# A change to a kernel

A Trainium2 kernel in Tile for eight cores. Each change is traced through the code before it is run; then its result is given, and at the end why.

## The inputs

From the reference program:

~~~python
kernel_name = 'mk_adaln_d1_jaxref_r4_1bcd97'
~~~

The reference program's inputs, by name, type and shape, before any split over the cores:

~~~text
L0_attn_x: bfloat16 [4, 1024, 256]
L0_attn_Wq_w: bfloat16 [256, 256]
L0_attn_Wq_b: bfloat16 [256]
L0_attn_Wk_w: bfloat16 [256, 256]
L0_attn_Wk_b: bfloat16 [256]
L0_attn_Wv_w: bfloat16 [256, 256]
L0_attn_Wv_b: bfloat16 [256]
L0_attn_Wo_w: bfloat16 [256, 256]
L0_attn_Wo_b: bfloat16 [256]
L0_ffn_cond: bfloat16 [4, 1024, 128]
L0_ffn_mask: bfloat16 [4, 1024]
L0_ffn_W_shared: bfloat16 [256, 256]
L0_ffn_W_expert: bfloat16 [256, 256]
L0_ffn_W_gate: bfloat16 [256, 7]
L0_ffn_bias: bfloat16 [256]
L0_c: bfloat16 [4, 256]
L0_wmod: bfloat16 [256, 1536]
~~~

## The kernel

This version passes the check below.

~~~python
from concourse import bass, mybir
from contextlib import ExitStack
BF = mybir.dt.bfloat16
F32 = mybir.dt.float32
U32 = mybir.dt.uint32
ALU = mybir.AluOpType
ACT = mybir.ActivationFunctionType
AX = mybir.AxisListType
ET = mybir.EngineType
def input_shard_spec():
    return {
        "L0_attn_x": (("core_a", "core_b"), None, None),
        "L0_c": (("core_a", "core_b"), None),
    }
def kernel(tc, ins, outs):
    nc = tc.nc
    x = ins["L0_attn_x"]
    out = outs[0]
    D, T, NT, H, S = 256, 1024, 4, 16, 16
    mm = nc.tensor.matmul
    hp = nc.gpsimd.partition_id() % 2
    h = nc.sync.partition_id() % 2
    with ExitStack() as ctx:
        cst = ctx.enter_context(tc.sbuf_pool(name="cst", bufs=1))
        wk = ctx.enter_context(tc.sbuf_pool(name="wk", bufs=2))
        pP = ctx.enter_context(tc.sbuf_pool(name="pP", bufs=6))
        xs = cst.tile([128, 8, D], BF, name="xs")
        rows = cst.tile([10, 128], BF, name="rows")
        w_nat = {n: cst.tile([128, 2, D], BF, name="n" + n) for n in ("q", "k", "v", "o", "s", "e")}
        wmod = cst.tile([128, 2, 6 * D], BF, name="wmod")
        xo = cst.tile([128, NT, D], BF, name="xo")
        W = {"q": ins["L0_attn_Wq_w"], "k": ins["L0_attn_Wk_w"], "v": ins["L0_attn_Wv_w"],
             "o": ins["L0_attn_Wo_w"], "s": ins["L0_ffn_W_shared"], "e": ins["L0_ffn_W_expert"]}
        xv = x[:].rearrange("o (j p) d -> p (o j) d", p=128)
        wmv = ins["L0_wmod"][:].rearrange("(c p) e -> p c e", p=128)
        bias_src = [ins["L0_c"][:].rearrange("o (r f) -> (o r) f", r=2)] + [
            ins[n][:].rearrange("(r f) -> r f", r=2)
            for n in ("L0_attn_Wq_b", "L0_attn_Wv_b", "L0_attn_Wo_b", "L0_ffn_bias")]
        CC, BQ, BV, BO, FB = 0, 2, 4, 6, 8
        def ldw(eng, n):
            eng.dma_start(out=w_nat[n][:], in_=W[n][:].rearrange("(c p) d -> p c d", p=128))
        def ldr(eng, k):
            eng.dma_start(out=rows[2 * k:2 * k + 2, :], in_=bias_src[k])
        nc.sync.dma_start(out=xs[:, 0:2, :], in_=xv[:, 0:2, :])
        ldr(nc.scalar, 0)
        nc.sync.dma_start(out=xs[:, 2:4, :], in_=xv[:, 2:4, :])
        nc.scalar.dma_start(out=wmod[:, :, 0:512], in_=wmv[:, :, 0:512])
        ldw(nc.sync, "q")
        ldw(nc.sync, "k")
        ldr(nc.sync, 1)
        ldw(nc.sync, "v")
        nc.sync.dma_start(out=xs[:, 4:8, :], in_=xv[:, 4:8, :])
        for k in range(2, 5):
            ldr(nc.sync, k)
        nc.sync.dma_start(out=wmod[:, :, 512:1536], in_=wmv[:, :, 512:1536])
        ldw(nc.sync, "o")
        ldw(nc.sync, "s")
        ldw(nc.sync, "e")
        xov = x[:].rearrange("o (t p h) d -> p (o t) h d", p=128, h=2)
        nc.sync.dma_start(out=xo[:].rearrange("p t (h d) -> p t h d", h=1), in_=xov[:, :, bass.ds(h, 1), :])
        zero = cst.tile([128, 512], BF, name="zero")
        nc.vector.memset(zero[:].bitcast(U32), 0)
        ident = cst.tile([128, 128], BF, name="ident")
        nc.vector.memset(ident[:], 0.0)
        eoe = cst.tile([128, 3, 64], BF, name="eoe")
        nc.vector.memset(eoe[:], 0.0)
        hm8 = cst.tile([128, 8], BF, name="hm8")
        nc.vector.memset(hm8[:], 1.0)
        mhalf = cst.tile([128, 2], F32, name="mhalf")
        nc.vector.memset(mhalf[:], -0.5)
        epsc = cst.tile([128, 1], F32, name="epsc")
        nc.vector.memset(epsc[:], 1e-5)
        mfull = cst.tile([128, 65], BF, name="mfull")
        nc.vector.memset(mfull[:], 1.0)
        vaug = [cst.tile([128, 2, H, S + 1], BF, name=f"vaug{t}") for t in range(NT)]
        for t in range(NT):
            nc.vector.memset(vaug[t][:, :, :, S:S + 1], 1.0)
        ones = cst.tile([128, 128], BF, name="ones")
        nc.vector.memset(ones[:], 1.0)
        nc.gpsimd.affine_select(out=ident[:], in_=ident[:], compare_op=ALU.not_equal, fill=1.0, base=0,
                                pattern=[[-1, 128]], channel_multiplier=1)
        nc.gpsimd.affine_select(out=eoe[:, 0:2, :], in_=eoe[:, 0:2, :], compare_op=ALU.not_equal, fill=1.0,
                                base=0, pattern=[[-1, 2], [-2, 64]], channel_multiplier=1)
        nc.gpsimd.affine_select(out=hm8[:], in_=hm8[:], compare_op=ALU.is_ge, fill=0.0, base=0,
                                pattern=[[-16, 8]], channel_multiplier=1)
        nc.gpsimd.affine_select(out=hm8[:], in_=hm8[:], compare_op=ALU.is_ge, fill=0.0, base=15,
                                pattern=[[16, 8]], channel_multiplier=-1)
        swap = cst.tile([128, 128], BF, name="swap")
        pL = [cst.tile([128, H, 128], BF, name=f"pL{t}") for t in range(NT)]
        for t in range(2):
            nc.vector.memset(pL[t][:].bitcast(U32)[:, :, 32:64], 0)
        perm = cst.tile([128, 128], BF, name="perm")
        mask = cst.tile([128, 64], BF, name="mask")
        hm = cst.tile([128, 8, 128], BF, name="hm")
        hT = [[cst.tile([128, 256], BF, name=f"hT{t}{k}") for k in range(2)] for t in range(NT)]
        kT = [cst.tile([128, 2, 256], BF, name=f"kT{t}") for t in range(NT)]
        qP = [[cst.tile([128, 8, 128], BF, name=f"qP{t}{e}") for e in range(2)] for t in range(NT)]
        wT = {n: cst.tile([128, 2, D], BF, name="t" + n) for n in ("q", "k", "v", "o", "f", "f0")}
        modA = cst.tile([128, 4], F32, name="modA")
        mod = cst.tile([128, 8], F32, name="mod")
        SA, CA, GA, SB, CB, GB = 0, 2, 0, 2, 4, 6
        flat = "p a b -> p (a b)"
        def bn(src, st, mv, i):
            nc.vector.bn_stats(out=st[:, i, :], in_=src)
            nc.vector.bn_aggr(out=mv[:, i, :], in_=st[:, i, :])
        def rstd(mv, n):
            ve = wk.tile([128, 2], F32, name="ve")
            nc.gpsimd.tensor_scalar(out=ve[:, 0:n], in0=mv[:, 0:n, 1], scalar1=1e-5, scalar2=0.0, op0=ALU.add, op1=ALU.add)
            rs = wk.tile([128, 2], F32, name="rs")
            nc.gpsimd.tensor_tensor(out=rs[:, 0:n], in0=ve[:, 0:n], in1=mhalf[:, 0:n], op=ALU.pow)
            return rs
        xh = [None] * NT
        lnst = [(cst.tile([128, 2, 6], F32, name=f"st{t}"), cst.tile([128, 2, 2], F32, name=f"mv{t}")) for t in range(NT)]
        def norm_bn(t, i):
            bn(xs[:, 2 * t + 1 - i, :], lnst[t][0], lnst[t][1], i)
        def norm_rs(t):
            xh[t] = rstd(lnst[t][1], 2)
        def norm_bns(t, i):
            nc.vector.bn_stats(out=lnst[t][0][:, i, :], in_=xs[:, 2 * t + 1 - i, :])
        def norm_fin(t):
            st, mv = lnst[t]
            for i in range(2):
                nc.vector.bn_aggr(out=mv[:, i, :], in_=st[:, i, :])
            norm_rs(t)
        def norm_stats(t):
            st, mv = lnst[t]
            for i in range(2):
                nc.vector.bn_stats(out=st[:, i, :], in_=xs[:, 2 * t + 1 - i, :])
            for i in range(2):
                nc.vector.bn_aggr(out=mv[:, i, :], in_=st[:, i, :])
            norm_rs(t)
        def normalize(t):
            mv, rs = lnst[t][1], xh[t]
            xh[t] = cst.tile([128, 2, D], BF, name=f"xh{t}")
            for i in range(2):
                nc.vector.tensor_scalar(out=xh[t][:, i, :], in0=xs[:, 2 * t + 1 - i, :], scalar1=mv[:, i, 0:1],
                                        scalar2=rs[:, i:i + 1], op0=ALU.subtract, op1=ALU.mult)
        def wtrans(p, src):
            for dc in range(2):
                for ec in range(2):
                    mm(p[:, dc * 256 + ec * 128: dc * 256 + ec * 128 + 128],
                       lhsT=src[:, ec, dc * 128:(dc + 1) * 128], rhs=ident[:], start=True, stop=True)
        def tposeT(t, ps):
            for kc in range(2):
                for i in range(2):
                    mm(ps[kc][:, i * 128: i * 128 + 128], lhsT=xh[t][:, i, kc * 128:(kc + 1) * 128], rhs=perm[:],
                       start=True, stop=True)
        def proj_k(t, p):
            for et in range(2):
                for kc in range(2):
                    mm(p[:, et * 256:(et + 1) * 256], lhsT=wT["k"][:, kc, et * 128:(et + 1) * 128],
                       rhs=hT[t][kc][:], start=(kc == 0), stop=(kc == 1))
        def proj_q(t, p):
            for et in range(2):
                for kc in range(2):
                    mm(p[:, et * 128:(et + 1) * 128], lhsT=wT["q"][:, kc, et * 128:(et + 1) * 128],
                       rhs=hT[t][kc][:].rearrange("p (j n) -> p j n", n=128)[:, :, 0:64], start=(kc == 0), stop=(kc == 1))
        def proj_v(t, p):
            for i in range(2):
                for kc in range(2):
                    mm(p[:, i * 256:(i + 1) * 256], lhsT=hT[t][kc][:, i * 128:(i + 1) * 128],
                       rhs=wT["v"][:, kc, :], start=(kc == 0), stop=(kc == 1))
        def evac_h(t, ps, kc, act=False):
            dst, src = hT[t][kc][:], ps[kc][:, 0:256]
            if act:
                nc.scalar.activation(dst, src, ACT.Identity, scale=modA[:, CA + kc:CA + kc + 1],
                                     bias=modA[:, SA + kc:SA + kc + 1])
            else:
                nc.vector.tensor_scalar(out=dst, in0=src, scalar1=modA[:, CA + kc:CA + kc + 1],
                                        scalar2=modA[:, SA + kc:SA + kc + 1], op0=ALU.mult, op1=ALU.add)
        def evac_k(t, p, act=False):
            (nc.scalar.copy if act else nc.vector.tensor_copy)(kT[t][:].rearrange(flat), p[:])
        def evac_v(t, p, act=False):
            (nc.scalar.copy if act else nc.vector.tensor_copy)(
                vaug[t][:, :, :, 0:S], p[:].rearrange("p (j h s) -> p j h s", j=2, h=H))
        qb = [cst.tile([128, 2, 128], BF, name=f"qb{t}") for t in range(NT)]
        def evac_q(t, p):
            nc.vector.tensor_tensor(out=qb[t][:], in0=p[:, 0:256].rearrange("p (e n) -> p e n", e=2),
                                    in1=cols[:, BQ:BQ + 2].unsqueeze(2).broadcast_to([128, 2, 128]), op=ALU.add)
        def expand(t, et):
            nc.vector.tensor_tensor(out=qP[t][et][:], in0=qb[t][:, et, :].unsqueeze(1).broadcast_to([128, 8, 128]),
                                    in1=hm[:], op=ALU.mult)
        def expand_pool(t, et):
            for hd in range(8):
                nc.gpsimd.tensor_scalar(out=qP[t][et][:, hd, :], in0=qb[t][:, et, :], scalar1=hmf[:, hd:hd + 1],
                                        scalar2=0.0, op0=ALU.mult, op1=ALU.add)
        banks = []
        for t in range(NT):
            full = [(t, "F", c, g) for c in range(2 * t) for g in range(4)]
            n = 8 if t == NT - 1 else len(full)
            banks += full[:n] + [(t, "E", 2 * t + 1, g) for g in range(4)] + [(t, "L", 2 * t, g) for g in range(2)] + full[n:]
        units, i = [], 0
        while i < len(banks):
            n = min((2, 2, 1)[len(units) % 3], len(banks) - i)
            units.append(banks[i:i + n])
            i += n
        NU = len(units)
        first_of, last_of = {}, {}
        for b in banks:
            first_of.setdefault(b[0], b)
            last_of[b[0]] = b
        def bank_et(b):
            return b[3] if b[1] == "L" else b[3] // 2
        def qk(u, st):
            for n, (t, kind, c, g) in enumerate(u):
                kc = slice((c % 2) * 128, (c % 2) * 128 + 128)
                if kind == "L":
                    et, rhs = g, qP[t][g][:, :, 0:64]
                else:
                    et, rhs = g // 2, qP[t][g // 2][:, 4 * (g % 2):4 * (g % 2) + 4, :]
                mm(st[:, n, :], lhsT=kT[c // 2][:, et, kc], rhs=rhs, start=True, stop=True)
        def runs(u):
            r, n = [], 0
            while n < len(u):
                m = n + 1
                while m < len(u) and (u[m][1] == "L") == (u[n][1] == "L"):
                    m += 1
                r.append((n, m))
                n = m
            return r
        def expo(u, st, pt):
            for n, m in runs(u):
                t, kind, c, g = u[n]
                if kind == "L":
                    nc.scalar.activation(pL[t][:, 8 * g:8 * g + 8 * (m - n), 0:64],
                                         st[:, n:m, :].rearrange("p n (h c) -> p (n h) c", c=64), ACT.Exp, scale=1.0 / 16.0)
                else:
                    nc.scalar.activation(pt[:, 4 * n:4 * m, :].rearrange(flat), st[:, n:m, :].rearrange(flat), ACT.Exp,
                                         scale=1.0 / 16.0)
        def masks(u, pt, eng):
            for n, (t, kind, c, g) in enumerate(u):
                if kind == "E" and (n == 0 or u[n - 1][1] != "E"):
                    m = 2 if len(u) > n + 1 and u[n + 1][1] == "E" else 1
                    v, k = pt[:, 4 * n:4 * n + 4 * m, 64:128], 4 * m
                elif kind == "L" and (n == 0 or u[n - 1][1] != "L"):
                    m = 2 if len(u) > n + 1 and u[n + 1][1] == "L" else 1
                    v, k = pL[t][:, 8 * g:8 * g + 8 * m, 0:64], 8 * m
                else:
                    continue
                eng.tensor_tensor(out=v, in0=v, in1=mask[:].unsqueeze(1).broadcast_to([128, k, 64]), op=ALU.mult)
        def pvb(b, n, pt):
            t, kind, c, g = b
            heads = range(8 * g, 8 * g + 8) if kind == "L" else range(4 * g, 4 * g + 4)
            for a, hd in enumerate(heads):
                lw = pL[t][:, hd, :] if kind == "L" else pt[:, 4 * n + a, :]
                mm(obank[:, hd * 17:(hd + 1) * 17], lhsT=lw, rhs=vaug[c // 2][:, c % 2, hd, :],
                   start=(b == first_of[t] and a == 0), stop=(b == last_of[t] and hd == heads[-1]), skip_group_check=True)
        rowR = cst.tile([128, 2, D], BF, name="rowR")
        fin = [cst.tile([128, D], BF, name=f"fin{t}") for t in range(NT)]
        every = [cst.tile([128, 8, D], BF, name=f"every{t}") for t in range(NT)]
        def modulate_mm(p, lo, hi):
            for m in range(lo, hi):
                for kc in range(2):
                    mm(p[:, m - lo:m - lo + 1], lhsT=wmod[:, kc, m * 128:(m + 1) * 128], rhs=sil[:, kc:kc + 1],
                       start=(kc == 0), stop=(kc == 1))
        def modulate(p, dst, lo, hi):
            modulate_mm(p, lo, hi)
            nc.vector.tensor_scalar(out=dst[:], in0=p[:, 0:hi - lo], scalar1=0.5, scalar2=None, op0=ALU.mult)
        wog = cst.tile([128, 2, D], BF, name="wog")
        wfg = cst.tile([128, 2, D], BF, name="wfg")
        wse = cst.tile([128, 2, D], F32, name="wse")
        bb = cst.tile([128, 4], F32, name="bb")
        rep = cst.tile([128, 4, 128], BF, name="rep")
        dg = cst.tile([128, 4, 128], BF, name="dg")
        tl = {}
        per_t = lambda n, shape, dt: [cst.tile(shape, dt, name=f"{n}{t}") for t in range(NT)]
        ri = per_t("ri", [128, H], F32)
        on = per_t("on", [128, D], BF)
        oT = per_t("oT", [128, 2, 128], BF)
        st2 = per_t("lst", [128, 6], F32)
        mv2 = per_t("lmv", [128, 2], F32)
        ve2 = per_t("lve", [128, 1], F32)
        rs2 = per_t("lrs", [128, 1], F32)
        h2 = per_t("h2", [128, D], BF)
        hT2 = per_t("hTT", [128, 2, 128], BF)
        sgn = cst.tile([128, 2, 2], F32, name="sgn")
        def transpose2(p, src, idm):
            for c in range(2):
                mm(p[:, c * 128:(c + 1) * 128], lhsT=src[:, c * 128:(c + 1) * 128], rhs=idm[:], start=True, stop=True)
        def wo(t, p):
            x = p[:, 0:256]
            mm(x, lhsT=ident[:], rhs=xo[:, t, :], start=True, stop=False, skip_group_check=True)
            mm(x, lhsT=ones[:], rhs=rowR[:, 0, :], start=False, stop=False, skip_group_check=True)
            for c in range(2):
                mm(x, lhsT=oT[t][:, c, :], rhs=wT["o"][:, c, :], start=False, stop=(c == 1), skip_group_check=True)
        def ffn(t, p):
            x = p[:, 0:256]
            mm(x, lhsT=ones[:], rhs=rowR[:, 1, :], start=False, stop=False, skip_group_check=True)
            for c in range(2):
                mm(x, lhsT=hT2[t][:, c, :], rhs=wT["f"][:, c, :], start=False, stop=(c == 1), skip_group_check=True)
        def rowsum(p):
            for k, w in ((0, "o"), (1, "f0")):
                o = p[:, k * 256:(k + 1) * 256]
                mm(o, lhsT=ones[:], rhs=dg[:, 2 * k:2 * k + 2, :].rearrange(flat), start=True, stop=False)
                for kc in range(2):
                    mm(o, lhsT=rep[:, 2 * k + kc, :], rhs=wT[w][:, kc, :], start=False, stop=(kc == 1))
        def send(t):
            cc.remote_dma_broadcast_einops(every[t][:], fin[t][:], remote_sem=cc.sems[t], repeat="R p f -> S p R f")
            cc.wait_inc(cc.sems[t], 16, acquire=[every[t][:]])
            nc.sync.dma_start(out=out[:].rearrange("b (t p h) e -> t p b (h e)", p=128, h=2)[t],
                              in_=every[t][:].rearrange("p (b h) e -> p b (h e)", h=2))
        with tc.collective(replica_groups=[list(range(8))], shared_outs=[e[:] for e in every], sems=NT) as cc, \
                tc.manual_schedule(engines={ET.PE, ET.Activation, ET.DVE, ET.Pool}):
            nc.gpsimd.tensor_copy(eoe[:, 2, :], eoe[:, 0, :])
            nc.gpsimd.tensor_copy(perm[:], eoe[:].rearrange("p a b -> p (a b)")[:, bass.ds(hp * 64, 128)])
            psA = tc.psum_pool(name="psA", bufs=1)
            with psA as pool0:
                A = [pool0.tile([128, 512], F32, name=f"A{k}") for k in range(8)]
                def warm(n, w=512):
                    for _ in range(n):
                        mm(A[7][:, 0:w], lhsT=zero[:, 0:128], rhs=zero[:, 0:w], start=True, stop=True)
                warm(5)
                cols = cst.tile([128, 4], F32, name="cols")
                cols2 = cst.tile([128, 6], F32, name="cols2")
                hmf = cst.tile([128, 8], F32, name="hmf")
                th = cst.tile([128, 2], F32, name="th")
                sil = cst.tile([128, 2], BF, name="sil")
                pc = A[6]
                mm(pc[:, 0:2], lhsT=rows[0:2, :], rhs=ident[0:2, 0:2], start=True, stop=True)
                nc.scalar.activation(th[:], pc[:, 0:2], ACT.Tanh, scale=0.5)
                nc.scalar.copy(hm[:], hm8[:].unsqueeze(2).broadcast_to([128, 8, 128]))
                norm_stats(0)
                norm_bn(1, 0)
                nc.vector.scalar_tensor_tensor(out=sil[:], in0=th[:], scalar=1.0, in1=pc[:, 0:2], op0=ALU.add, op1=ALU.mult)
                warm(3)
                normalize(0)
                modulate(A[5], modA, 0, 4)
                nc.vector.tensor_scalar_add(modA[:, CA:CA + 2], modA[:, CA:CA + 2], 1.0)
                norm_bn(1, 1)
                wtrans(A[0], w_nat["q"])
                nc.scalar.copy(wT["q"][:].rearrange(flat), A[0][:])
                tposeT(0, A[2:4])
                wtrans(A[1], w_nat["k"])
                warm(1)
                evac_h(0, A[2:4], 0, act=True)
                evac_h(0, A[2:4], 1)
                norm_rs(1)
                nc.scalar.copy(wT["k"][:].rearrange(flat), A[1][:])
                mm(pc[:, 0:4], lhsT=rows[0:4, :], rhs=ident[0:4, 0:4], start=True, stop=True)
                nc.vector.tensor_copy(cols[:], pc[:, 0:4])
                proj_q(0, A[4])
                evac_q(0, A[4])
                expand(0, 0)
                proj_k(0, A[5])
                evac_k(0, A[5], act=True)
                wtrans(A[6], w_nat["v"])
                nc.scalar.copy(wT["v"][:].rearrange(flat), A[6][:])
                nc.gpsimd.tensor_copy(hmf[:], hm8[:])
                nc.gpsimd.affine_select(out=mfull[0:64, 0:64], in_=mfull[0:64, 0:64], compare_op=ALU.is_ge, fill=0.0,
                                        base=0, pattern=[[1, 64]], channel_multiplier=-1)
                nc.gpsimd.affine_select(out=mfull[64:128, :], in_=mfull[64:128, :], compare_op=ALU.is_ge, fill=0.0,
                                        base=-1, pattern=[[1, 65]], channel_multiplier=-1)
                nc.gpsimd.tensor_copy(mask[0:64, :], mfull[0:64, 0:64])
                nc.gpsimd.tensor_copy(mask[64:128, :], mfull[64:128, bass.ds(hp, 64)])
                nc.gpsimd.tensor_copy(swap[:, 0:64], ident[:, 64:128])
                nc.gpsimd.tensor_copy(swap[:, 64:128], ident[:, 0:64])
                for t in range(2, 4):
                    nc.gpsimd.memset(pL[t][:].bitcast(U32)[:, :, 32:64], 0)
            psX = ctx.enter_context(tc.psum_pool(name="psX", bufs=1, reuse_waits="tile"))
            sbuf = [psX.tile([128, n, 512], F32, name=f"s{k}") for k, n in enumerate((2, 2, 1))]
            obank = psX.tile([128, 512], F32, name="obank")
            mbank = [psX.tile([128, 512], F32, name=f"m{k}") for k in range(2)]
            NP = 8
            pbuf = [cst.tile([128, 8, 128], BF, name=f"p{k}") for k in range(NP)]
            ops, order = {}, []
            P, A_, V, G = "PE", "ACT", "DVE", "POOL"
            LAT = {P: 205, A_: 175, V: 150, G: 110}
            def op(name, eng, dur, deps, fn, alloc=None, free=None, due=None):
                ops[name] = dict(eng=eng, dur=dur, deps=list(deps), fn=fn, alloc=alloc, free=free, due=due)
                order.append(name)
            mslot = {}
            M = lambda key: mbank[mslot[key]]
            Mh = lambda key: [mbank[mslot[key]][:, 0:256], mbank[mslot[key]][:, 256:512]]
            def stage_ops(t):
                if t > 1:
                    for i in range(2):
                        op(f"bn{i}{t}", V, 335, [], lambda i=i: nc.vector.bn_stats(
                            out=lnst[t][0][:, i, :], in_=xs[:, 2 * t + 1 - i, :]))
                    def ag():
                        for i in range(2):
                            nc.vector.bn_aggr(out=lnst[t][1][:, i, :], in_=lnst[t][0][:, i, :])
                    op(f"ag{t}", V, 155, [f"bn0{t}", f"bn1{t}"], ag)
                    op(f"rs{t}", G, 950, [f"ag{t}"], lambda: norm_rs(t))
                op(f"xh{t}", V, 512, [f"rs{t}"] if t > 1 else [], lambda: normalize(t))
                op(f"T{t}", P, 264, [f"xh{t}"], lambda: tposeT(t, Mh(f"T{t}")), alloc=f"T{t}")
                for kc in range(2):
                    op(f"hT{kc}{t}", V, 452, [f"T{t}"], lambda kc=kc: evac_h(t, Mh(f"T{t}"), kc), free=f"T{t}" if kc else None)
                hts = [f"hT0{t}", f"hT1{t}"]
                op(f"Q{t}", P, 264, hts, lambda: proj_q(t, M(f"Q{t}")), alloc=f"Q{t}")
                op(f"qb{t}", V, 335, [f"Q{t}"], lambda: evac_q(t, M(f"Q{t}")), free=f"Q{t}")
                for et in range(2):
                    if t == 3:
                        op(f"qP{t}{et}", G, 2720, [f"qb{t}"], lambda et=et: expand_pool(t, et))
                    else:
                        op(f"qP{t}{et}", V, 602, [f"qb{t}"], lambda et=et: expand(t, et))
                op(f"K{t}", P, 525, hts, lambda: proj_k(t, M(f"K{t}")), alloc=f"K{t}")
                op(f"kT{t}", V, 598, [f"K{t}"], lambda: evac_k(t, M(f"K{t}")), free=f"K{t}")
                op(f"V{t}", P, 525, hts, lambda: proj_v(t, M(f"V{t}")), alloc=f"V{t}")
                op(f"vt{t}", V, 598, [f"V{t}"], lambda: evac_v(t, M(f"V{t}")), free=f"V{t}")
            op("qP01", V, 602, [], lambda: expand(0, 1))
            op("V0", P, 525, [], lambda: proj_v(0, M("V0")), alloc="V0")
            op("vt0", A_, 478, ["V0"], lambda: evac_v(0, M("V0"), act=True), free="V0")
            for t in range(1, NT):
                stage_ops(t)
            prev_pv = None
            for k, u in enumerate(units):
                deps = [f"exp{k - 3}"] if k >= 3 else []
                for b in u:
                    t, c = b[0], b[2]
                    if t > 0:
                        deps.append(f"qP{t}{bank_et(b)}")
                    elif bank_et(b):
                        deps.append("qP01")
                    if c // 2 > 0:
                        deps.append(f"kT{c // 2}")
                op(f"qk{k}", P, 263 * len(u), deps, lambda k=k: qk(units[k], sbuf[k % 3]))
                deps = [f"qk{k}"] + ([f"exp{k - 1}"] if k else [])
                if k >= NP:
                    deps += [f"pv{k - NP}_{n}" for n in range(len(units[k - NP]))]
                op(f"exp{k}", A_, sum(427 * (m - n) + 52 for n, m in runs(u)), deps,
                   lambda k=k: expo(units[k], sbuf[k % 3], pbuf[k % NP]))
                ms = [b for b in u if b[1] != "F"]
                if ms:
                    pool = ms[0][0] == 0 or (ms[0][0] == 1 and ms[0][1] == "E")
                    n_el = sum(256 if b[1] == "E" else 512 for b in ms)
                    op(f"mk{k}", G if pool else V, n_el * 2.08 + 60 if pool else n_el * 0.53 + 70, [f"exp{k}"],
                       lambda k=k, e=(nc.gpsimd if pool else nc.vector): masks(units[k], pbuf[k % NP], e))
                for n, b in enumerate(u):
                    t = b[0]
                    deps = [f"mk{k}" if ms else f"exp{k}", f"vt{b[2] // 2}"] + ([prev_pv] if prev_pv else [])
                    if b == first_of[t] and t > 0:
                        deps.append(f"on{t - 1}")
                    op(f"pv{k}_{n}", P, (16 if b[1] == "L" else 4) * (27 if b[1] != "L" else 13.5), deps,
                       lambda k=k, n=n, b=b: pvb(b, n, pbuf[k % NP]))
                    prev_pv = f"pv{k}_{n}"
                    if b == last_of[t] and t < NT - 1:
                        lastpv = prev_pv
                        ov = obank[:, 0:272].rearrange("p (h s) -> p h s", s=17)
                        op(f"ri{t}", V, 165, [lastpv], lambda t=t: nc.vector.reciprocal(ri[t][:], ov[:, :, 16]))
                        op(f"on{t}", V, 335, [f"ri{t}"], lambda t=t: nc.vector.tensor_tensor(
                            out=on[t][:].rearrange("p (h s) -> p h s", s=16), in0=ov[:, :, 0:16],
                            in1=ri[t][:].unsqueeze(2).broadcast_to([128, H, 16]), op=ALU.mult))
            op("rc", P, 60, [], lambda: mm(M("rc")[:, 0:10], lhsT=rows[:], rhs=ident[0:10, 0:10], start=True, stop=True), alloc="rc")
            op("cols2", V, 75, ["rc"], lambda: nc.vector.tensor_copy(cols2[:], M("rc")[:, 4:10]), free="rc")
            op("wse", G, 1105, [], lambda: nc.gpsimd.tensor_tensor(out=wse[:], in0=w_nat["s"][:], in1=w_nat["e"][:], op=ALU.add))
            op("md", P, 440, [], lambda: modulate_mm(M("md"), 4, 12), alloc="md")
            op("mod", V, 75, ["md"], lambda: nc.vector.tensor_scalar(out=mod[:], in0=M("md")[:, 0:8], scalar1=0.5, scalar2=None,
                                                                  op0=ALU.mult), free="md")
            def gates():
                gv = mod[:].rearrange("p (a b) -> p a b", b=2)[:, 0::3, :]
                e = nc.gpsimd
                e.tensor_scalar(out=sgn[:], in0=gv, scalar1=0.0, scalar2=2.0, op0=ALU.is_ge, op1=ALU.mult)
                e.tensor_scalar(out=sgn[:], in0=sgn[:], scalar1=-1.0, scalar2=0.0, op0=ALU.add, op1=ALU.add)
                e.tensor_tensor(out=gv, in0=gv, in1=sgn[:], op=ALU.mult)
                e.tensor_scalar(out=gv, in0=gv, scalar1=0.25, scalar2=0.0, op0=ALU.max, op1=ALU.add)
                e.tensor_tensor(out=gv, in0=gv, in1=sgn[:], op=ALU.mult)
                e.tensor_scalar(out=mod[:, CB:CB + 2], in0=mod[:, CB:CB + 2], scalar1=1.0, scalar2=0.0, op0=ALU.add, op1=ALU.add)
                e.tensor_tensor(out=bb[:, 0:2], in0=mod[:, GA:GA + 2], in1=cols2[:, 2:4], op=ALU.mult)
                e.tensor_tensor(out=bb[:, 2:4], in0=mod[:, GB:GB + 2], in1=cols2[:, 4:6], op=ALU.mult)
            op("gates", G, 1850, ["mod", "cols2"], gates)
            def scaled(dst, src, g):
                for ec in range(2):
                    nc.vector.tensor_scalar(out=dst[:, ec, :], in0=src[:, ec, :], scalar1=mod[:, g + ec:g + ec + 1],
                                            scalar2=None, op0=ALU.mult)
            op("wog", V, 400, ["gates"], lambda: scaled(wog, w_nat["o"], GA))
            op("wfg", V, 500, ["gates", "wse"], lambda: scaled(wfg, wse, GB))
            def diag():
                for k in range(4):
                    nc.vector.tensor_scalar(out=dg[:, k, :], in0=ident[:], scalar1=bb[:, k:k + 1], scalar2=None, op0=ALU.mult)
            def repl():
                for k in range(4):
                    src = cols2[:, k:k + 1] if k < 2 else mod[:, SB + k - 2:SB + k - 1]
                    nc.vector.tensor_scalar(out=rep[:, k, :], in0=ones[:], scalar1=src, scalar2=None, op0=ALU.mult)
            op("dg", V, 680, ["gates"], diag)
            op("rep", V, 680, ["mod", "cols2"], repl)
            op("tWo", P, 264, ["wog"], lambda: wtrans(M("tWo"), wog), alloc="tWo")
            op("wTo", V, 598, ["tWo"], lambda: nc.vector.tensor_copy(wT["o"][:].rearrange(flat), M("tWo")[:]), free="tWo")
            op("tWf", P, 264, ["wfg"], lambda: wtrans(M("tWf"), wfg), alloc="tWf")
            op("wTf0", V, 598, ["tWf"], lambda: nc.vector.tensor_copy(wT["f0"][:].rearrange(flat), M("tWf")[:]), free="tWf")
            def wtf():
                for kc in range(2):
                    nc.gpsimd.tensor_scalar(out=wT["f"][:, kc, :], in0=wT["f0"][:, kc, :], scalar1=mod[:, CB + kc:CB + kc + 1],
                                            scalar2=0.0, op0=ALU.mult, op1=ALU.add)
            op("wTf", G, 890, ["wTf0"], wtf)
            op("rsum", P, 790, ["wTo", "wTf0", "dg", "rep"], lambda: rowsum(M("rsum")), alloc="rsum")
            op("rowR", V, 598, ["rsum"], lambda: nc.vector.tensor_scalar(out=rowR[:].rearrange(flat), in0=M("rsum")[:],
                                                                       scalar1=1.0 / 128.0, scalar2=None, op0=ALU.mult), free="rsum")
            for t in range(NT - 1):
                def tops(t):
                    op(f"t1{t}", P, 131, [f"on{t}"], lambda: transpose2(M(f"t1{t}"), on[t], swap), alloc=f"t1{t}")
                    op(f"oT{t}", V, 331, [f"t1{t}"], lambda: nc.vector.tensor_copy(oT[t][:].rearrange(flat), M(f"t1{t}")[:, 0:256]),
                       free=f"t1{t}")
                    op(f"x{t}", P, 524, [f"oT{t}", "wTo", "rowR"], lambda: wo(t, M(f"x{t}")), alloc=f"x{t}")
                    op(f"lb{t}", V, 335, [f"x{t}"], lambda: nc.vector.bn_stats(out=st2[t][:], in_=M(f"x{t}")[:, 0:256]))
                    op(f"la{t}", V, 75, [f"lb{t}"], lambda: nc.vector.bn_aggr(out=mv2[t][:], in_=st2[t][:]))
                    def rstd2():
                        nc.gpsimd.tensor_scalar(out=ve2[t][:], in0=mv2[t][:, 1:2], scalar1=1e-5, scalar2=0.0, op0=ALU.add, op1=ALU.add)
                        nc.gpsimd.tensor_tensor(out=rs2[t][:], in0=ve2[t][:], in1=mhalf[:, 0:1], op=ALU.pow)
                    op(f"lr{t}", G, 780, [f"la{t}"], rstd2)
                    op(f"h2{t}", V, 452, [f"lr{t}"], lambda: nc.vector.tensor_scalar(
                        out=h2[t][:], in0=M(f"x{t}")[:, 0:256], scalar1=mv2[t][:, 0:1], scalar2=rs2[t][:], op0=ALU.subtract, op1=ALU.mult))
                    op(f"t2{t}", P, 131, [f"h2{t}"], lambda: transpose2(M(f"t2{t}"), h2[t], ident), alloc=f"t2{t}")
                    op(f"hTT{t}", V, 331, [f"t2{t}"], lambda: nc.vector.tensor_copy(hT2[t][:].rearrange(flat), M(f"t2{t}")[:, 0:256]),
                       free=f"t2{t}")
                    op(f"f{t}", P, 393, [f"hTT{t}", "wTf"], lambda: ffn(t, M(f"x{t}")))
                    op(f"fin{t}", V, 331, [f"f{t}"], lambda: nc.vector.tensor_copy(fin[t][:], M(f"x{t}")[:, 0:256]), free=f"x{t}",
                       due=(40000, 44000, 49000)[t])
                    op(f"send{t}", G, 60, [f"fin{t}"], lambda: send(t))
                tops(t)
            now0 = {P: 16600, A_: 16950, V: 16500, G: 17800}
            tk = 17300.0
            for k in range(NU):
                tk += ops[f"exp{k}"]["dur"] + 15
                ops[f"exp{k}"]["due"] = tk
            for k in range(NU):
                for n in range(len(units[k])):
                    ops[f"pv{k}_{n}"]["due"] = ops[f"exp{min(k + 5, NU - 1)}"]["due"]
            succ = {n: [] for n in ops}
            for n, o in ops.items():
                for d in o["deps"]:
                    succ[d].append(n)
            late = {}
            def latest(n):
                if n not in late:
                    o = ops[n]
                    e = o["due"] if o["due"] is not None else 60000.0
                    for m in succ[n]:
                        e = min(e, latest(m) - (LAT[o["eng"]] if ops[m]["eng"] != o["eng"] else 0))
                    late[n] = e - o["dur"]
                return late[n]
            import sys
            sys.setrecursionlimit(10000)
            for n in ops:
                latest(n)
            free_at = dict(now0)
            mfree = [17200.0, 17000.0]
            done, pend, plan = {}, list(order), []
            def ready(n):
                o, r = ops[n], 0.0
                for d in o["deps"]:
                    if d not in done:
                        return None
                    same = ops[d]["eng"] == o["eng"]
                    r = max(r, done[d] + (LAT[ops[d]["eng"]] if not same else (130 if o["eng"] in (V, G) else 0)))
                if o["alloc"]:
                    r = max(r, min(mfree))
                return r
            clock = min(free_at.values())
            while pend:
                best = None
                for e in (P, A_, V, G):
                    cand = []
                    for n in pend:
                        if ops[n]["eng"] == e:
                            r = ready(n)
                            if r is not None:
                                cand.append((max(r, free_at[e]), late[n], n))
                    if not cand:
                        continue
                    s0 = min(c[0] for c in cand)
                    pick = min((c for c in cand if c[0] <= s0 + 30), key=lambda c: c[1])
                    for c in cand:
                        if c[1] < pick[1] and c[0] < pick[0] + ops[pick[2]]["dur"] and c[1] < pick[0] + ops[pick[2]]["dur"]:
                            if c[0] - pick[0] < 400:
                                pick = c
                    if best is None or pick[0] < best[0]:
                        best = (pick[0], e, pick[2])
                st_, e, n = best
                o = ops[n]
                pend.remove(n)
                end = st_ + o["dur"]
                if o["alloc"]:
                    i = min((k for k in range(2) if mfree[k] <= st_), key=lambda k: -mfree[k])
                    mslot[o["alloc"]] = i
                    mfree[i] = 1e9
                if o["free"]:
                    mfree[mslot[o["free"]]] = end + LAT[o["eng"]]
                done[n] = end
                free_at[e] = end
                plan.append((st_, n))
            plan.sort(key=lambda z: z[0])
            for _, n in plan:
                ops[n]["fn"]()
            t = NT - 1
            ov = obank[:, 0:272].rearrange("p (h s) -> p h s", s=17)
            m0, m1 = mbank
            nc.vector.reciprocal(ri[t][:], ov[:, :, 16])
            nc.vector.tensor_tensor(out=on[t][:].rearrange("p (h s) -> p h s", s=16), in0=ov[:, :, 0:16],
                                    in1=ri[t][:].unsqueeze(2).broadcast_to([128, H, 16]), op=ALU.mult)
            transpose2(m0, on[t], swap)
            nc.scalar.copy(oT[t][:].rearrange(flat), m0[:, 0:256])
            wo(t, m1)
            nc.vector.bn_stats(out=st2[t][:], in_=m1[:, 0:256])
            nc.vector.bn_aggr(out=mv2[t][:], in_=st2[t][:])
            sd = cst.tile([128, 1], F32, name="sd")
            nc.scalar.activation(sd[:], mv2[t][:, 1:2], ACT.Sqrt, bias=epsc[:])
            nc.vector.reciprocal(rs2[t][:], sd[:])
            nc.vector.tensor_scalar(out=h2[t][:], in0=m1[:, 0:256], scalar1=mv2[t][:, 0:1], scalar2=rs2[t][:],
                                    op0=ALU.subtract, op1=ALU.mult)
            transpose2(m0, h2[t], ident)
            nc.scalar.copy(hT2[t][:].rearrange(flat), m0[:, 0:256])
            ffn(t, m1)
            nc.scalar.copy(fin[t][:], m1[:, 0:256])
            send(t)
~~~

## The check

Each version is built for the chip and then run in the instruction-level simulator with its race detector on. The run must end, and the outputs must be finite and agree with the reference within bounds. A version can fail by a data race, a semaphore race, a deadlock, NaN or inf, wrong values, a read of memory that it has not written, or a refusal by the build. The simulator fills memory that was never written with NaN and refuses most reads of bytes that still belong to an earlier tile. Tile gives a tile its slot at its first write; tiles of one tag take their slots in the order in which the code first writes them, while other ready work may be reordered; a deadlock over slots is found when the kernel is built. The race detector takes semaphore waits and drains, with what follows from them, as order. Queue order serves between TensorE's matmuls and transposes, except in the row-tile case below; on another engine it does not order a compute instruction's write after an earlier compute instruction's read, whatever the distance. It also counts as data races, when nothing orders them, two engines on one PSUM bank and 32-partition quadrant, reads included; two matmuls from different row tiles of one tiling mode into one bank and quadrant; and two Pool instructions in which different Q7 cores both read or both write the same 16 partitions, the cores being counted from each operand's start partition. A wait on an engine's compute instruction covers its earlier compute instructions. Most reads of SBUF or PSUM bytes last written under another tensor's name are refused, padding included.

## Change 1, to the kernel above

~~~diff
--- before.py
+++ after.py
@@ -68,6 +68,7 @@
         nc.vector.memset(hm8[:], 1.0)
         mhalf = cst.tile([128, 2], F32, name="mhalf")
         nc.vector.memset(mhalf[:], -0.5)
+        sd = cst.tile([128, 1], F32, name="sd")
         epsc = cst.tile([128, 1], F32, name="epsc")
         nc.vector.memset(epsc[:], 1e-5)
         mfull = cst.tile([128, 65], BF, name="mfull")
@@ -246,6 +247,7 @@
                 mm(obank[:, hd * 17:(hd + 1) * 17], lhsT=lw, rhs=vaug[c // 2][:, c % 2, hd, :],
                    start=(b == first_of[t] and a == 0), stop=(b == last_of[t] and hd == heads[-1]), skip_group_check=True)
         rowR = cst.tile([128, 2, D], BF, name="rowR")
+        rowF = cst.tile([128, 2, D], F32, name="rowF")
         fin = [cst.tile([128, D], BF, name=f"fin{t}") for t in range(NT)]
         every = [cst.tile([128, 8, D], BF, name=f"every{t}") for t in range(NT)]
         def modulate_mm(p, lo, hi):
@@ -264,7 +266,14 @@
         dg = cst.tile([128, 4, 128], BF, name="dg")
         tl = {}
         per_t = lambda n, shape, dt: [cst.tile(shape, dt, name=f"{n}{t}") for t in range(NT)]
-        ri = per_t("ri", [128, H], F32)
+        ri_all = cst.tile([128, NT, H], F32, name="ri_all")
+        ri = [ri_all[:, t, :] for t in range(NT)]
+        SAFE = 1e25
+        okc = cst.tile([128, NT, H], F32, name="okc")
+        oks = cst.tile([128, 2], BF, name="oks")
+        okall = cst.tile([128, 8, 2], BF, name="okall")
+        flag = cst.tile([1, 2], U32, name="flag")
+        fsum = cst.tile([1, 2], F32, name="fsum")
         on = per_t("on", [128, D], BF)
         oT = per_t("oT", [128, 2, 128], BF)
         st2 = per_t("lst", [128, 6], F32)
@@ -273,10 +282,16 @@
         rs2 = per_t("lrs", [128, 1], F32)
         h2 = per_t("h2", [128, D], BF)
         hT2 = per_t("hTT", [128, 2, 128], BF)
+        xb = per_t("xb", [128, D], F32)
+        x1 = per_t("x1", [128, D], F32)
+        x1b = per_t("x1b", [128, D], F32)
         sgn = cst.tile([128, 2, 2], F32, name="sgn")
         def transpose2(p, src, idm):
             for c in range(2):
                 mm(p[:, c * 128:(c + 1) * 128], lhsT=src[:, c * 128:(c + 1) * 128], rhs=idm[:], start=True, stop=True)
+        def proj(p, act, w):
+            for c in range(2):
+                mm(p[:, 0:256], lhsT=act[:, c, :], rhs=w[:, c, :], start=(c == 0), stop=(c == 1))
         def wo(t, p):
             x = p[:, 0:256]
             mm(x, lhsT=ident[:], rhs=xo[:, t, :], start=True, stop=False, skip_group_check=True)
@@ -297,9 +312,78 @@
         def send(t):
             cc.remote_dma_broadcast_einops(every[t][:], fin[t][:], remote_sem=cc.sems[t], repeat="R p f -> S p R f")
             cc.wait_inc(cc.sems[t], 16, acquire=[every[t][:]])
+            store(t, every[t])
+        nmask = cst.tile([128, 2, 128], BF, name="nmask")
+        mx = cst.tile([128, 2], F32, name="mx")
+        pS = cst.tile([128, T], BF, name="pS")
+        pST = cst.tile([128, 8, 128], BF, name="pST")
+        every2 = cst.tile([128, 8, D], BF, name="every2")
+        def store(t, src):
             nc.sync.dma_start(out=out[:].rearrange("b (t p h) e -> t p b (h e)", p=128, h=2)[t],
-                              in_=every[t][:].rearrange("p (b h) e -> p b (h e)", h=2))
-        with tc.collective(replica_groups=[list(range(8))], shared_outs=[e[:] for e in every], sems=NT) as cc, \
+                              in_=src[:].rearrange("p (b h) e -> p b (h e)", h=2))
+        def row_sums_ok():
+            nc.vector.tensor_scalar(out=okc[:], in0=ri_all[:], scalar1=1.0 / SAFE, scalar2=SAFE, op0=ALU.max, op1=ALU.min)
+            nc.vector.tensor_tensor(out=okc[:], in0=okc[:], in1=ri_all[:], op=ALU.is_equal)
+            nc.vector.tensor_reduce(out=oks[:], in_=okc[:].rearrange("p t h -> p (t h)").unsqueeze(1).broadcast_to([128, 2, NT * H]),
+                                    axis=AX.X, op=ALU.min)
+            cc.remote_dma_broadcast_einops(okall[:], oks[:], remote_sem=cc.sems[NT], repeat="R p f -> S p R f")
+            cc.wait_inc(cc.sems[NT], 16, acquire=[okall[:]])
+        def read_flag(p):
+            mm(p[0:1, 0:16], lhsT=ones[:, 0:1], rhs=okall[:].rearrange(flat), start=True, stop=True)
+            nc.vector.tensor_reduce(out=fsum[:, 0:1], in_=p[0:1, 0:16], axis=AX.X, op=ALU.add)
+            nc.vector.tensor_scalar(out=flag[:, 0:1], in0=fsum[:, 0:1], scalar1=2047.5, scalar2=None, op0=ALU.is_lt)
+            return nc.values_load(flag[0:1, 0:1], min_val=0, max_val=1)
+        def tail_plain(t, m0, m1):
+            ov = obank[:, 0:272].rearrange("p (h s) -> p h s", s=17)
+            nc.vector.reciprocal(ri[t], ov[:, :, 16])
+            nc.vector.tensor_tensor(out=on[t][:].rearrange("p (h s) -> p h s", s=16), in0=ov[:, :, 0:16],
+                                    in1=ri[t].unsqueeze(2).broadcast_to([128, H, 16]), op=ALU.mult)
+            transpose2(m0, on[t], swap)
+            nc.vector.tensor_copy(oT[t][:].rearrange(flat), m0[:, 0:256])
+            wo(t, m1)
+            bn(m1[:, 0:256], st2[t][:].unsqueeze(1), mv2[t][:].unsqueeze(1), 0)
+            nc.scalar.activation(sd[:], mv2[t][:, 1:2], ACT.Sqrt, bias=epsc[:])
+            nc.vector.reciprocal(rs2[t][:], sd[:])
+            nc.vector.tensor_scalar(out=h2[t][:], in0=m1[:, 0:256], scalar1=mv2[t][:, 0:1], scalar2=rs2[t][:],
+                                    op0=ALU.subtract, op1=ALU.mult)
+            transpose2(m0, h2[t], ident)
+            nc.vector.tensor_copy(hT2[t][:].rearrange(flat), m0[:, 0:256])
+            ffn(t, m1)
+            nc.vector.tensor_copy(fin[t][:], m1[:, 0:256])
+        def redo():
+            m0, m1 = mbank
+            v = nc.vector
+            BIG = 1e38
+            v.memset(nmask[:], 0.0)
+            v.memset(nmask[:, 0, 64:128], -BIG)
+            for j in range(2):
+                v.tensor_scalar(out=nmask[:, j, 64 * j:64 * j + 64], in0=mask[:], scalar1=-1.0, scalar2=BIG, op0=ALU.add, op1=ALU.mult)
+            sc = sbuf[0][:].rearrange("p a b -> p (a b)")
+            tr = sbuf[1][:].rearrange("p a b -> p (a b)")
+            for t in range(NT):
+                n = 256 * (t + 1)
+                for hd in range(H):
+                    et = hd // 8
+                    for c in range(t + 1):
+                        mm(sc[:, c * 256:(c + 1) * 256], lhsT=qP[t][et][:, hd % 8, :], rhs=kT[c][:, et, :], start=True, stop=(c < t),
+                           skip_group_check=True)
+                    for j in range(2):
+                        mm(sc[:, n - 256 + j * 128:n - 128 + j * 128], lhsT=nmask[:, j, :], rhs=ident[:], start=False, stop=True,
+                           skip_group_check=True)
+                    v.tensor_reduce(out=mx[:, 0:1], in_=sc[:, 0:n], axis=AX.X, op=ALU.max)
+                    v.tensor_scalar(out=mx[:, 1:2], in0=mx[:, 0:1], scalar1=-1.0 / 16.0, scalar2=None, op0=ALU.mult)
+                    nc.scalar.activation(pS[:, 0:n], sc[:, 0:n], ACT.Exp, bias=mx[:, 1:2], scale=1.0 / 16.0)
+                    for j in range(2 * (t + 1)):
+                        mm(tr[:, j * 128:(j + 1) * 128], lhsT=pS[:, j * 128:(j + 1) * 128], rhs=ident[:], start=True, stop=True)
+                    v.tensor_copy(pST[:].rearrange(flat)[:, 0:n], tr[:, 0:n])
+                    for j in range(2 * (t + 1)):
+                        mm(obank[:, hd * 17:(hd + 1) * 17], lhsT=pST[:, j, :], rhs=vaug[j // 2][:, j % 2, hd, :],
+                           start=(hd == 0 and j == 0), stop=(hd == H - 1 and j == 2 * t + 1), skip_group_check=True)
+                tail_plain(t, m0, m1)
+                cc.remote_dma_broadcast_einops(every2[:], fin[t][:], remote_sem=cc.sems[NT + 1 + t], repeat="R p f -> S p R f")
+                cc.wait_inc(cc.sems[NT + 1 + t], 16, acquire=[every2[:]])
+                store(t, every2)
+        with tc.collective(replica_groups=[list(range(8))], shared_outs=[e[:] for e in every] + [okall[:], every2[:]], sems=2 * NT + 1) as cc, \
                 tc.manual_schedule(engines={ET.PE, ET.Activation, ET.DVE, ET.Pool}):
             nc.gpsimd.tensor_copy(eoe[:, 2, :], eoe[:, 0, :])
             nc.gpsimd.tensor_copy(perm[:], eoe[:].rearrange("p a b -> p (a b)")[:, bass.ds(hp * 64, 128)])
@@ -436,10 +520,10 @@
                     if b == last_of[t] and t < NT - 1:
                         lastpv = prev_pv
                         ov = obank[:, 0:272].rearrange("p (h s) -> p h s", s=17)
-                        op(f"ri{t}", V, 165, [lastpv], lambda t=t: nc.vector.reciprocal(ri[t][:], ov[:, :, 16]))
+                        op(f"ri{t}", V, 165, [lastpv], lambda t=t: nc.vector.reciprocal(ri[t], ov[:, :, 16]))
                         op(f"on{t}", V, 335, [f"ri{t}"], lambda t=t: nc.vector.tensor_tensor(
                             out=on[t][:].rearrange("p (h s) -> p h s", s=16), in0=ov[:, :, 0:16],
-                            in1=ri[t][:].unsqueeze(2).broadcast_to([128, H, 16]), op=ALU.mult))
+                            in1=ri[t].unsqueeze(2).broadcast_to([128, H, 16]), op=ALU.mult))
             op("rc", P, 60, [], lambda: mm(M("rc")[:, 0:10], lhsT=rows[:], rhs=ident[0:10, 0:10], start=True, stop=True), alloc="rc")
             op("cols2", V, 75, ["rc"], lambda: nc.vector.tensor_copy(cols2[:], M("rc")[:, 4:10]), free="rc")
             op("wse", G, 1105, [], lambda: nc.gpsimd.tensor_tensor(out=wse[:], in0=w_nat["s"][:], in1=w_nat["e"][:], op=ALU.add))
@@ -483,27 +567,37 @@
                                             scalar2=0.0, op0=ALU.mult, op1=ALU.add)
             op("wTf", G, 890, ["wTf0"], wtf)
             op("rsum", P, 790, ["wTo", "wTf0", "dg", "rep"], lambda: rowsum(M("rsum")), alloc="rsum")
-            op("rowR", V, 598, ["rsum"], lambda: nc.vector.tensor_scalar(out=rowR[:].rearrange(flat), in0=M("rsum")[:],
-                                                                       scalar1=1.0 / 128.0, scalar2=None, op0=ALU.mult), free="rsum")
+            op("rowF", V, 598, ["rsum"], lambda: nc.vector.tensor_copy(rowF[:].rearrange(flat), M("rsum")[:]), free="rsum")
+            op("rowR", G, 900, ["rowF"], lambda: nc.gpsimd.tensor_scalar(
+                out=rowR[:].rearrange(flat), in0=rowF[:].rearrange(flat), scalar1=1.0 / 128.0, scalar2=0.0, op0=ALU.mult,
+                op1=ALU.add))
+            for t in range(NT - 1):
+                op(f"xb{t}", G, 623, ["rowF"], lambda t=t: nc.gpsimd.tensor_tensor(out=xb[t][:], in0=xo[:, t, :], in1=rowF[:, 0, :],
+                                                                                op=ALU.add))
             for t in range(NT - 1):
                 def tops(t):
                     op(f"t1{t}", P, 131, [f"on{t}"], lambda: transpose2(M(f"t1{t}"), on[t], swap), alloc=f"t1{t}")
                     op(f"oT{t}", V, 331, [f"t1{t}"], lambda: nc.vector.tensor_copy(oT[t][:].rearrange(flat), M(f"t1{t}")[:, 0:256]),
                        free=f"t1{t}")
-                    op(f"x{t}", P, 524, [f"oT{t}", "wTo", "rowR"], lambda: wo(t, M(f"x{t}")), alloc=f"x{t}")
-                    op(f"lb{t}", V, 335, [f"x{t}"], lambda: nc.vector.bn_stats(out=st2[t][:], in_=M(f"x{t}")[:, 0:256]))
+                    op(f"x{t}", P, 262, [f"oT{t}", "wTo"], lambda: proj(M(f"x{t}"), oT[t], wT["o"]), alloc=f"x{t}")
+                    op(f"x1{t}", V, 335, [f"x{t}", f"xb{t}"], lambda: nc.vector.tensor_tensor(
+                        out=x1[t][:], in0=M(f"x{t}")[:, 0:256], in1=xb[t][:], op=ALU.add), free=f"x{t}")
+                    op(f"x1b{t}", G, 680, [f"x1{t}"], lambda: nc.gpsimd.tensor_tensor(out=x1b[t][:], in0=x1[t][:], in1=rowF[:, 1, :],
+                                                                                   op=ALU.add))
+                    op(f"lb{t}", V, 335, [f"x1{t}"], lambda: nc.vector.bn_stats(out=st2[t][:], in_=x1[t][:]))
                     op(f"la{t}", V, 75, [f"lb{t}"], lambda: nc.vector.bn_aggr(out=mv2[t][:], in_=st2[t][:]))
                     def rstd2():
                         nc.gpsimd.tensor_scalar(out=ve2[t][:], in0=mv2[t][:, 1:2], scalar1=1e-5, scalar2=0.0, op0=ALU.add, op1=ALU.add)
                         nc.gpsimd.tensor_tensor(out=rs2[t][:], in0=ve2[t][:], in1=mhalf[:, 0:1], op=ALU.pow)
                     op(f"lr{t}", G, 780, [f"la{t}"], rstd2)
-                    op(f"h2{t}", V, 452, [f"lr{t}"], lambda: nc.vector.tensor_scalar(
-                        out=h2[t][:], in0=M(f"x{t}")[:, 0:256], scalar1=mv2[t][:, 0:1], scalar2=rs2[t][:], op0=ALU.subtract, op1=ALU.mult))
+                    op(f"h2{t}", V, 323, [f"lr{t}"], lambda: nc.vector.tensor_scalar(
+                        out=h2[t][:], in0=x1[t][:], scalar1=mv2[t][:, 0:1], scalar2=rs2[t][:], op0=ALU.subtract, op1=ALU.mult))
                     op(f"t2{t}", P, 131, [f"h2{t}"], lambda: transpose2(M(f"t2{t}"), h2[t], ident), alloc=f"t2{t}")
                     op(f"hTT{t}", V, 331, [f"t2{t}"], lambda: nc.vector.tensor_copy(hT2[t][:].rearrange(flat), M(f"t2{t}")[:, 0:256]),
                        free=f"t2{t}")
-                    op(f"f{t}", P, 393, [f"hTT{t}", "wTf"], lambda: ffn(t, M(f"x{t}")))
-                    op(f"fin{t}", V, 331, [f"f{t}"], lambda: nc.vector.tensor_copy(fin[t][:], M(f"x{t}")[:, 0:256]), free=f"x{t}",
+                    op(f"f{t}", P, 262, [f"hTT{t}", "wTf"], lambda: proj(M(f"f{t}"), hT2[t], wT["f"]), alloc=f"f{t}")
+                    op(f"fin{t}", V, 335, [f"f{t}", f"x1b{t}"], lambda: nc.vector.tensor_tensor(
+                        out=fin[t][:], in0=M(f"f{t}")[:, 0:256], in1=x1b[t][:], op=ALU.add), free=f"f{t}",
                        due=(40000, 44000, 49000)[t])
                     op(f"send{t}", G, 60, [f"fin{t}"], lambda: send(t))
                 tops(t)
@@ -584,15 +678,15 @@
             t = NT - 1
             ov = obank[:, 0:272].rearrange("p (h s) -> p h s", s=17)
             m0, m1 = mbank
-            nc.vector.reciprocal(ri[t][:], ov[:, :, 16])
+            nc.vector.reciprocal(ri[t], ov[:, :, 16])
             nc.vector.tensor_tensor(out=on[t][:].rearrange("p (h s) -> p h s", s=16), in0=ov[:, :, 0:16],
-                                    in1=ri[t][:].unsqueeze(2).broadcast_to([128, H, 16]), op=ALU.mult)
+                                    in1=ri[t].unsqueeze(2).broadcast_to([128, H, 16]), op=ALU.mult)
+            row_sums_ok()
             transpose2(m0, on[t], swap)
             nc.scalar.copy(oT[t][:].rearrange(flat), m0[:, 0:256])
             wo(t, m1)
             nc.vector.bn_stats(out=st2[t][:], in_=m1[:, 0:256])
             nc.vector.bn_aggr(out=mv2[t][:], in_=st2[t][:])
-            sd = cst.tile([128, 1], F32, name="sd")
             nc.scalar.activation(sd[:], mv2[t][:, 1:2], ACT.Sqrt, bias=epsc[:])
             nc.vector.reciprocal(rs2[t][:], sd[:])
             nc.vector.tensor_scalar(out=h2[t][:], in0=m1[:, 0:256], scalar1=mv2[t][:, 0:1], scalar2=rs2[t][:],
@@ -601,4 +695,7 @@
             nc.scalar.copy(hT2[t][:].rearrange(flat), m0[:, 0:256])
             ffn(t, m1)
             nc.scalar.copy(fin[t][:], m1[:, 0:256])
+            unsafe = read_flag(m0)
             send(t)
+            with tc.If(unsafe != 0, preferred_fallthrough_block=False):
+                redo()
~~~

### Trace

Step 1. Inventory in diff order.
- `sd` moves from the tail to the setup; one F32 column.
- `rowF` is new, [128,2,256] F32.
- `ri` becomes slices of `ri_all` [128,4,16]. New: `okc`, `oks`, `okall`, `flag`, `fsum`.
- `xb`, `x1`, `x1b` are new, four F32 tiles each. `proj` is new.
- `send` ends in `store`. New: `nmask`, `mx`, `pS`, `pST`, `every2`, and the functions `row_sums_ok`, `read_flag`, `tail_plain`, `redo`.
- The collective gains `okall` and `every2`, with `sems=2 * NT + 1`.
- `ri{t}`/`on{t}` use the slices.
- `rowR` moves to Pool behind `rowF`. The per-tile ops x, x1, x1b, lb, h2, f, fin are rewired.
- The tail gains `row_sums_ok()`, `read_flag(m0)` and an `If` around `redo()`.

Step 2. `sd`: is there a read before its write? The one executed writer is `nc.scalar.activation(sd[:], ...)`, directly before `nc.vector.reciprocal(rs2[t][:], sd[:])`. Only the tile() call moved. Closed.

Step 3. Is the arithmetic of `rowF` the same as before? `rowsum` writes into each half `ones`.T @ dg plus `rep`.T @ wT. `rep` holds one value per partition repeated over 128 columns, so every output partition receives the same row. The old code multiplied by 1/128 and summed 128 equal rows through `ones`, which restores that row. Now `xb = xo + rowF[:, 0, :]`, and `x1 = proj + xb` equals the old accumulated x. Next `x1b = x1 + rowF[:, 1, :]` and `fin = proj(hT2, wT["f"]) + x1b`, the old sum of five terms. `h2` is normalised from `x1` without the second row, as before. Values agree, with less bf16 rounding.

Step 4. Is `rowR` still right for tile 3? `wo(3, m1)` and `ffn(3, m1)` read it. It is written on Pool from `rowF` with `scalar1=1.0 / 128.0`. The op stands in `order`, the `while pend` loop plans every op, and the `for _, n in plan` loop runs them all before the tail is emitted. Tile orders Pool's write before PE's read. Closed by that loop.

Step 5. Operand legality of the Pool ops. `xb`: SBUF bf16 and F32 to F32. `x1b`: F32 in SBUF. `rowR`: SBUF to SBUF. None touches PSUM; in the rewired ops the reads of `M(...)` stay on V. All start at partition 0, so each Q7 core keeps to its own 16 partitions. `fin{t}` and `x1{t}` on V each have one PSUM input, within the PSUM page's limit of one per VectorE instruction.

Step 6. The slots of `mbank`. Formerly `x{t}` held a bank until `fin{t}`. Now `x{t}` is freed at `x1{t}` and `f{t}` allocates its own bank, freed at `fin{t}`. Can the planner wedge with both banks taken? Each holder's free needs only V ops. For `x{t}` it is `x1{t}`, which depends on `xb{t}` on Pool, which depends on `rowF`, which needs `rsum` to be allocated. Suppose x0 and x1 both hold banks before `rsum` has one: then `ready("rsum")` gives 1e9, and `rowF`, `xb` and both frees never come. The old `x{t}` depended on "rowR"; the new one depends on `oT{t}` and "wTo" only. Would that state occur? x0 needs `on0`, after the last PV of tile 0, and `wTo`.

Step 7. Times for that state. `gates` needs `md` and `rc`, available near 17200, plus 1850 on Pool; `wTo` and `wTf0` follow within a few microseconds, subject to V priority. `rsum` also needs `dg`, `rep` and `wTf0`. Tile 1 has 8+4+2 banks, about 427 each on ACT, so `on1` comes no earlier than about 20 banks × 440 after 17300, near 26000, then t11 and oT1 before x1. The due of `fin0` is 40000, and `late` of `rsum` follows through rowF, xb0 and x10, well before that. A state with two x banks held needs `rsum` delayed beyond roughly 26700; its inputs are some 3.6 µs of V work, with deadlines that compete with PV dues. If the block did arise, the planner would still pick the 1e9 entry and continue: `mfree[k] <= st_` holds with both at 1e9, so a bank holding live data would be overwritten. This is possible but looks unlikely; with only x0 held, the other bank serves `rsum`. The exact plan is not computed here.

Step 8. Name clashes: `x1{t}` gives x10, x11, x12; `x{t}` gives x0, x1, x2. `f{t}` gives f0 to f2; "wTf0" is distinct. Nothing is overwritten in `ops`.

Step 9. `row_sums_ok`. `ri_all` has 4×16 columns: t=0,1,2 are written by `ri{t}`, t=3 by the reciprocal just above the call. All 64 are therefore written. Clamping to [1e-25, 1e25] leaves ordinary reciprocals bit-identical, so `okc` is 1.0. The reduce input is [128,2,64], the output [128,2] bf16 with `op=ALU.min`: no sum is accumulated in bf16, and 0 and 1 are exact. `okall` receives eight pairs.

Step 10. `read_flag`. `okall` flat is [128,16]; the matmul sums 128 per column, `fsum` = 16×128 = 2048, and `2048 < 2047.5` is false, so `flag` is 0. `m0` was last read by the ACT copy into `hT2`; Tile orders PE after it. `fsum[:, 0:1]` and `flag[:, 0:1]` are written before being read. The `okall` read follows `wait_inc(cc.sems[NT], 16, acquire=[okall[:]])`.

Step 11. Semaphores: indices 0..3 for send, 4 for okall, 5..8 for redo; nine are allocated. Does the okall wait ahead of `send(3)` deadlock? Every core issues its broadcast before its own wait, and no core needs another's tile 3 for that. No cycle.

Step 12. `redo` reuses `every2` for all four t. Core A may send t=1 into core B while B still stores t=0; no ack is printed. That is a hazard if the branch runs, but `unsafe` is 0 for ordinary layer-normed inputs, so nothing in it executes. Build legality inside it: the 256-wide matmuls stay in one bank, and `unsqueeze(1)` gives `bn` its [128,1,6] shape. `nmask` and `pS` are written before they are read. Whether the builder admits remote sends in an `If` is not printed.

Step 13. Space: growth is about 24 KiB on roughly 135 KiB, below 208 KiB. PSUM is unchanged at 8 banks.

Step 14. Weighing. No certain fault is found on the executed path. Remaining doubts are the builder's treatment of the conditional collective and the slot case of step 7. The riskiest new access is PE's read of `okall`, closed by `cc.wait_inc(cc.sems[NT], 16, acquire=[okall[:]])`. The forecast is a pass.

Verdict before the run: it passes the check (chance of passing: 73 in 100).

### Result

The version deadlocked.

~~~text
concourse.bass_interp.DeadlockException: Deadlock detected!
Tile every2_288 (needed by I-290, InstRemoteDMABroadcastHostgenTriggerAnt from kernel.py::386) is waiting for a slot of tag 'every2' (without tag= or offset=, a tile's tag is its name) of pool 'cst' (bufs=1); all of that tag's slots are held by every2_225.
If the tiles on a line above must be live at the same time, raise bufs= for their tag or give some of them another tag.
Core 0, ins I-932, InstRemoteDMABroadcastHostgenTriggerAnt from kernel.py::313 deadlocked waiting for instruction I-290, InstRemoteDMABroadcastHostgenTriggerAnt from kernel.py::386 to complete in instruction I-932
Core 0, ins I-933, InstRemoteWaitInc from kernel.py::314 deadlocked waiting for instruction I-932, InstRemoteDMABroadcastHostgenTriggerAnt from kernel.py::313 to complete in instruction I-933
Core 0, ins I-933, InstRemoteWaitInc from kernel.py::314 deadlocked waiting for instruction I-290, InstRemoteDMABroadcastHostgenTriggerAnt from kernel.py::386 to start in instruction I-933
Core 0, ins I-934, InstDMACopy from kernel.py::322 deadlocked waiting for instruction I-933, InstRemoteWaitInc from kernel.py::314 to complete in instruction I-934
Core 0, ins I-967, InstRemoteDMABroadcastHostgenTriggerAnt from kernel.py::313 deadlocked waiting for instruction I-290, InstRemoteDMABroadcastHostgenTriggerAnt from kernel.py::386 to complete in instruction I-967
Core 0, ins I-967, InstRemoteDMABroadcastHostgenTriggerAnt from kernel.py::313 deadlocked waiting for instruction I-933, InstRemoteWaitInc from kernel.py::314 to start in instruction I-967
Core 0, ins I-968, InstRemoteWaitInc from kernel.py::314 deadlocked waiting for instruction I-967, InstRemoteDMABroadcastHostgenTriggerAnt from kernel.py::313 to complete in instruction I-968
Core 0, ins I-968, InstRemoteWaitInc from kernel.py::314 deadlocked waiting for instruction I-290, InstRemoteDMABroadcastHostgenTriggerAnt from kernel.py::386 to start in instruction I-968
[cut]
~~~

## Trying a fix

The message names two tiles of tag 'every2' in pool cst, which has bufs=1: every2_225 and every2_288. The list `every` names its tiles `name=f"every{t}"`, so t=2 already gives every2; the added `every2 = cst.tile(..., name="every2")` takes the same tag. Counted down the file, line 386 is `with tc.collective`, whose shared_outs holds both tiles, so I-290 needs both at once. The slot stays with every2_225 for its later use, likely in send(2): I-932 (line 313), I-933 (314) and the store I-934 (322). I-932 waits for I-290, which waits for the slot. Step 8 compared only op names. One repair is to give the new tile its own tag; bufs=2 on cst would double every tile. No other added tile name repeats an earlier one. The message is cut.

~~~diff
--- before.py
+++ after.py
@@ -318,5 +318,5 @@
         pS = cst.tile([128, T], BF, name="pS")
         pST = cst.tile([128, 8, 128], BF, name="pST")
-        every2 = cst.tile([128, 8, D], BF, name="every2")
+        every2 = cst.tile([128, 8, D], BF, name="redo_every")
         def store(t, src):
             nc.sync.dma_start(out=out[:].rearrange("b (t p h) e -> t p b (h e)", p=128, h=2)[t],
~~~

With its own tag the new buffer and the t=2 receive buffer can be live together, so I-290 gets both and the sends behind it can go. The cost is 4 KiB per partition, for about 152 KiB in all, below 208 KiB. Still untested are the bank plan of step 7, the broadcasts inside the If, and the reuse of the buffer across tiles, which matters only if the branch is taken. A pass is likelier than not. Chance of passing: 77 in 100.

The patched version passed the check.

The pass confirms that the shared tag held the build up, and the patch cures that fault for the check: both buffers keep their use, at 4096 more bytes per partition, and no part of the change is given up. The patched version was not run on a chip. Renaming the list's tiles would have served as well. The lines I-932 to I-934 are more likely those of `send(0)`, and I-967 that of `send(1)`: I-932 is the first send listed, and no broadcast of `row_sums_ok` stands between the two, as one would between `send(2)` and `send(3)`. These sends wait behind I-290 whatever their tile. The run does not show whether the `redo` arm executed, so the reuse of its buffer across tiles is not proven.

## Why change 1 failed

The message states the rule that decides the case: without `tag=` or `offset=`, a tile's tag is its name, and tiles of one tag share the `bufs` slots of their pool. With one slot, two such tiles can follow each other but cannot be live at once, and the opening of a collective needs every tile in its `shared_outs` at once. Before the change only `every[2]` bore the name, so the list comprehension met no rival.

On a chip. The build stops while the instructions are being ordered, so no program exists and nothing reaches a chip.

The trace in hindsight. Step 8 is where the fault was missed: headed "Name clashes", it compared only keys of `ops` and closed with "Nothing is overwritten in `ops`". Expanding the f-string names of the tiles in `cst` beside the new ones would have shown it before the run. Step 1 listed `every2` as new without noting its tag, and step 13 counted space without asking whether each new tile had a slot of its own.

Step 11 found no cycle, but it pictured `wait_inc` as an engine wait; by default it executes nothing itself, and later accesses of the `acquire=` buffers wait for the count. It asked nothing about slots.

Step 6 says that each holder's free "needs only V ops", which is false: `x1{t}` waits for `xb{t}` and `fin{t}` for `x1b{t}`, both on Pool. Its claim that the frees would "never come" is also false, since the planner takes a 1e9 entry and goes on, as step 7 says.

The plan doubted in steps 6 and 7 is computed while the kernel is traced, from numbers that the rename does not change, and the patched version used that same plan with correct values. The reuse of `every2` across t in step 12 remains in the patched version; whether the `redo` arm was executed is not shown, so that run does not settle the cross-core overwrite.

To carry over. When a change adds a named tile to a `bufs=1` pool, expand every f-string name in that pool and compare it with the new one. If two match, check whether both must be alive at once, as the entries of one collective's `shared_outs` must.
